# A change to a kernel

A Trainium2 kernel in Tile for eight cores. Each change is traced through the code before it is run; then its result is given, and at the end why.

## The inputs

From the reference program:

~~~python
kernel_name = 'mk_decoder_preln_d1_seqx_r8_7b2801'
~~~

The reference program's inputs, by name, type and shape, before any split over the cores:

~~~text
x: bfloat16 [128, 64, 128]
ctx_1024: bfloat16 [128, 64, 128]
L0_attn_Wq: bfloat16 [128, 128]
L0_attn_Wk: bfloat16 [8, 128]
L0_attn_Wv: bfloat16 [8, 128]
L0_xattn_Wi0: bfloat16 [512, 256]
L0_xattn_Wh0: bfloat16 [512, 128]
L0_xattn_bi0: bfloat16 [512]
L0_xattn_bh0: bfloat16 [512]
L0_xattn_Wi1: bfloat16 [512, 128]
L0_xattn_Wh1: bfloat16 [512, 128]
L0_xattn_bi1: bfloat16 [512]
L0_xattn_bh1: bfloat16 [512]
L0_xattn_Wq: bfloat16 [128, 128]
L0_xattn_Wo: bfloat16 [128, 256]
L0_xattn_bo: bfloat16 [128]
L0_ffn_router_W: bfloat16 [128, 8]
L0_ffn_router_b: bfloat16 [8]
L0_ffn_W1: bfloat16 [8, 128, 512]
L0_ffn_b1: bfloat16 [8, 512]
L0_ffn_W2: bfloat16 [8, 512, 128]
L0_ffn_b2: bfloat16 [8, 128]
~~~

## The kernel

This version passes the check below.

~~~python
import bisect
import heapq
from contextlib import ExitStack
import numpy as np
import ml_dtypes
import concourse.bass as bass
import concourse.tile as tile
from concourse import mybir
BF = mybir.dt.bfloat16
F32 = mybir.dt.float32
AF = mybir.ActivationFunctionType
OP = mybir.AluOpType
AX = mybir.AxisListType
NEG = -1e30
LO, HI = 1e-30, 1e30
LATE = 2050.0
MOE4 = 4
NB = 16
NG = 2
GB = NB // NG
T = 64
TQ = 8
NC_ = T // TQ
SEGS = [(t, 8) for t in range(0, 56, 8)] + [(56, 4), (60, 2), (62, 1), (63, 1)]
NS = len(SEGS)
SHARD = ("core_a", "core_b", "hbm")
PSUM = "P:"
def input_shard_spec():
    return {"x": (SHARD, None, None), "ctx_1024": (SHARD, None, None)}
def _constants():
    p = np.arange(128)
    eye = np.eye(128)
    cols = {}
    cols["I1"] = eye
    cols["I05"] = 0.5 * eye
    cols["I025"] = 0.25 * eye
    cols["C"] = eye - 1.0 / 128
    cols["ONE"] = np.ones((128, 128))
    sub = eye.copy()
    sub[127, :] = -1
    sub[:, 127] = 0
    cols["SUB"] = sub
    bt = np.zeros((128, 128))
    bt[16, :64] = 1
    bt[17, 64:] = 1
    cols["BT"] = bt
    n = GB
    a = np.zeros((128, 6 * n))
    b = np.zeros((128, 5 * n))
    for g in range(4):
        v = 1.0 if g == 2 else 0.5
        s = slice(g * n, g * n + n)
        for r in (g, g + 4):
            (a if g < 3 else b)[r, s] = v
            (b if g < 3 else a)[8 + r, s] = v
    a[18, 4 * n + 1 :: 2] = 1
    b[16, 4 * n + 1 :: 2] = NEG
    b[17, 4 * n :: 2] = NEG
    cols["OHA"] = a
    cols["OHB"] = b
    cols["M8"] = (p[:, None] // 8 == np.arange(16)[None, :]).astype(float)
    cols["TS"] = (p[:, None] % 8 == np.arange(8)[None, :]).astype(float)
    off, parts, o = {}, [], 0
    for k, v in cols.items():
        off[k] = (o, o + v.shape[1])
        o += v.shape[1]
        parts.append(v)
    return np.concatenate(parts, 1).astype(ml_dtypes.bfloat16), off
class Op:
    __slots__ = ("eng", "fn", "hold", "lat", "deps", "start", "idx", "alt", "crit", "t0", "w")
class Sched:
    def __init__(self):
        self.reset()
    def reset(self):
        self.ops = []
        self.lastw = {}
        self.reads = {}
        self.acc = {}
    def add(self, alts, r=(), w=()):
        o = Op()
        o.alt = alts
        o.eng, o.fn, o.hold, o.lat = alts[0]
        o.start = None
        o.crit = False
        o.w = w
        o.t0 = 0.0
        o.idx = len(self.ops)
        deps = {}
        def dep(d, war):
            deps[d] = min(deps.get(d, 1), 1 if war else 0)
        for k in r:
            if not k.startswith(PSUM) and k in self.lastw:
                dep(self.lastw[k], False)
        for k in w:
            if not k.startswith(PSUM):
                if k in self.lastw:
                    dep(self.lastw[k], False)
                for x in self.reads.get(k, ()):
                    dep(x, True)
        for k, wr in [(k, False) for k in r] + [(k, True) for k in w]:
            if k.startswith(PSUM):
                for x, xw in self.acc.get(k, ()):
                    if x is not o and (wr or xw):
                        dep(x, not xw)
                self.acc.setdefault(k, []).append((o, wr))
                if wr and len(self.acc[k]) > 1 and o.eng != "PE":
                    pass
                self._trim(k, o)
        for k in r:
            if not k.startswith(PSUM):
                self.reads.setdefault(k, []).append(o)
        for k in w:
            if not k.startswith(PSUM):
                self.lastw[k] = o
                self.reads[k] = []
        o.deps = list(deps.items())
        self.ops.append(o)
        return o
    def _trim(self, k, o):
        a = self.acc[k]
        if len(a) > 64:
            self.acc[k] = a[-64:]
    @staticmethod
    def ready(o, eng, slack=0.0):
        t = 0.0
        for d, war in o.deps:
            if d.eng == eng:
                s = d.start + (d.hold if war or eng == "PE" else d.lat)
            elif war:
                s = d.start + d.hold + 110 + slack
            else:
                s = d.start + d.lat + slack
            if s > t:
                t = s
        return t
    def run_chain(self, ops, t0):
        free = {}
        nextcrit = {}
        todo = {id(o) for o in ops}
        users = {}
        left = {}
        heap = []
        for o in ops:
            n = 0
            for d, _ in o.deps:
                if id(d) in todo:
                    users.setdefault(id(d), []).append(o)
                    n += 1
            left[id(o)] = n
            if not n:
                self.push(heap, nextcrit, max(t0, self.ready(o, o.eng)), o)
        while heap:
            t, i, o = heapq.heappop(heap)
            if o.t0 > t:
                heapq.heappush(heap, (o.t0, i, o))
                continue
            f = free.get(o.eng, t0)
            if f > t + 1e-6:
                heapq.heappush(heap, (f, i, o))
                continue
            nc_ = nextcrit.setdefault(o.eng, [])
            if o.crit:
                nc_.remove((o.start, o.idx))
            elif nc_ and nc_[0][0] < t + o.hold - 5:
                heapq.heappush(heap, (max(nc_[0][0], t) + 1, i, o))
                continue
            o.start = t
            free[o.eng] = t + o.hold
            for u in users.get(id(o), ()):
                left[id(u)] -= 1
                if not left[id(u)]:
                    self.push(heap, nextcrit, max(t0, self.ready(u, u.eng)), u)
        self.tl = {}
        for o in sorted(ops, key=lambda o: o.start):
            self.tl.setdefault(o.eng, []).append((o.start, o.start + o.hold))
    @staticmethod
    def push(heap, nextcrit, t, o):
        heapq.heappush(heap, (t, o.idx, o))
        if o.crit:
            o.start = t
            bisect.insort(nextcrit.setdefault(o.eng, []), (t, o.idx))
    def backfill(self, ops, t0, slack=40.0):
        for o in ops:
            best = None
            for eng, fn, hold, lat in o.alt:
                tl = self.tl.setdefault(eng, [])
                t = max(t0, self.ready(o, eng, slack))
                for d, _ in o.deps:
                    if d.eng == eng:
                        t = max(t, d.start + d.hold)
                i = bisect.bisect_left(tl, (t, 0.0))
                if i and tl[i - 1][1] > t:
                    t = tl[i - 1][1]
                while i < len(tl) and tl[i][0] < t + hold + 5:
                    t = max(t, tl[i][1])
                    i += 1
                if best is None or t + lat < best[0]:
                    best = (t + lat, t, i, eng, fn, hold, lat)
            _, t, i, o.eng, o.fn, o.hold, o.lat = best
            o.start = t
            self.tl[o.eng].insert(i, (t, t + o.hold))
    def emit(self, ops):
        for o in sorted(ops, key=lambda o: (o.start, o.idx)):
            o.fn()
def kernel(tc, ins, outs):
    K(tc, ins, outs).run()
class K:
    def __init__(self, tc, ins, outs):
        self.tc, self.nc, self.ins, self.out = tc, tc.nc, ins, outs[0]
        self.S = Sched()
        self.now = True
        self.safe = False
        self.bufs = {}
    def rec(self, alts, r, w, crit=False):
        if self.now:
            alts[self.rr % len(alts)][1]()
            self.rr += 1
        else:
            o = self.S.add(alts, r, w)
            o.crit = crit
    rr = 0
    def mm(self, out, lhsT, rhs, start, r=(), w=(), n=None, small=False, crit=False):
        n = n or int(np.prod(rhs.shape[1:]))
        hold = max(27.0, 0.834 * n) + (110 if small else 0)
        fn = lambda: self.nc.tensor.matmul(out, lhsT=lhsT, rhs=rhs, start=start, stop=True, skip_group_check=True)
        self.rec([("PE", fn, hold, hold + 183)], r, w, crit)
    def act(self, out, in_, func, r=(), w=(), n=None, sb=0, crit=False, post=152, **kw):
        n = n or int(np.prod(in_.shape[1:]))
        hold = 52 + 0.834 * n + (42 if sb else 0) + (93 if "accum_out" in kw else 0)
        self.rec([self._act(out, in_, func, hold, post, **kw)], r, w, crit)
    def _act(self, out, in_, func, hold, post=172, **kw):
        return ("ACT", lambda: self.nc.scalar.activation(out, in_, func, **kw), hold, hold + post)
    def dve(self, fn, r=(), w=(), n=0, hold=None, crit=False, post=135):
        hold = hold if hold is not None else 68 + 1.042 * n
        self.rec([("DVE", lambda: fn(self.nc.vector), hold, hold + post)], r, w, crit)
    def pool(self, fn, hold, r=(), w=()):
        self.rec([("POOL", lambda: fn(self.nc.gpsimd), hold, hold + 200)], r, w)
    def evac(self, out, in_, r=(), w=(), relu=False):
        n = int(np.prod(in_.shape[1:]))
        if n == 256 and not self.now:
            for h in range(2):
                s = slice(128 * h, 128 * h + 128)
                self.evac(out[:, s], in_[:, s], r, [f"{k}_{h}" for k in w], relu)
            return
        ha, hd = 52 + 0.834 * n, 68 + 1.042 * n
        a = self._act(out, in_, AF.Relu if relu else AF.Copy, ha)
        if relu:
            f = lambda: self.nc.vector.tensor_scalar(out, in_, 0.0, None, OP.max)
        else:
            f = lambda: self.nc.vector.tensor_copy(out, in_)
        self.rec([a, ("DVE", f, hd, hd + 150)], r, w)
    def half(self, k, col):
        return f"{k}_{col // 128}"
    def buf(self, name, shape, dt, k=2):
        l, i = self.bufs.get(name, ([], 0))
        if len(l) < k:
            l.append(self.per.tile(list(shape), dt, name=f"{name}_{len(l)}"))
        self.bufs[name] = (l, i + 1)
        return l[i % k], f"{name}_{i % k}"
    def bank(self):
        b = self.banks[self.bi % len(self.banks)]
        self.bi += 1
        return self.B[b], f"{PSUM}{b}"
    def ps(self):
        return self.bank()[0]
    def run(self):
        tc = self.tc
        with tc.sbuf_pool(name="per", bufs=1) as per, tc.psum_pool(name="pp", bufs=1) as pp:
            self.per = per
            self.B = [pp.tile([128, 512], F32, name=f"bank{i}") for i in range(8)]
            self.banks, self.bi = list(range(8)), 0
            self.load()
            self.weights()
            self.ln1()
            self.alloc()
            with tc.manual_schedule(engines={mybir.EngineType.PE}):
                self.attn_chunk(0)
            self.now = False
            S = self.S
            for t in range(T):
                for g in range(NG):
                    n0 = len(S.ops)
                    self.step(t, g)
                    for o in S.ops[n0:]:
                        o.t0 = LATE * g
            chain = list(S.ops)
            S.run_chain(chain, 0.0)
            n0 = len(S.ops)
            self.banks, self.bi = list(range(2 * NG + 1, 8)), 0
            for c in range(1, NC_):
                self.banks, self.bi = [4, 5], 0
                self.attn_chunk(c)
            self.banks, self.bi = [6, 7], 0
            self.moe_weights()
            self.check_sums(NC_)
            for k in range(NS):
                if k == MOE4:
                    self.banks = [4, 5, 6, 7]
                self.moe_seg(k)
                self.gather(k)
            S.backfill(S.ops[n0:], 0.0)
            for k in range(NS):
                print(k, [round(o.start / 1e3, 1) for o in S.ops if f"Y{k}" in o.w], "from", round([o for o in S.ops if f"a1_{SEGS[k][0] + SEGS[k][1] - 1}" in o.w][0].start / 1e3, 1))
            print([(k, round(o.start / 1e3, 1)) for o in S.ops for k in o.w if k[:4] == "xn2_"])
            with tc.manual_schedule():
                S.emit(S.ops)
            self.now = True
            self.fallback()
    def load(self):
        nc, per, ins = self.nc, self.per, self.ins
        S, A = nc.sync, nc.scalar
        x, ctx = ins["x"], ins["ctx_1024"]
        self.x_sb = per.tile([128, 8, 128], BF, name="x_sb")
        self.ctx = per.tile([128, 8, 128], BF, name="ctx")
        f = lambda a: a[:, :, :].rearrange("(n j) t d -> (j t) n d", j=2)
        arr, off = _constants()
        cd = nc.inline_tensor(arr, name="consts")
        ct = per.tile([128, arr.shape[1]], BF, name="ct")
        for j in range(2):
            (S if j == 0 else A).dma_start(out=self.x_sb[64 * j : 64 * j + 64], in_=x[:, :, :].rearrange("(n j) t d -> j t n d", j=2)[j])
        S.dma_start(out=ct[:], in_=cd[:, :])
        self.c = {k: ct[:, a:b] for k, (a, b) in off.items()}
        def w(name, shape, ap, eng):
            t = per.tile(shape, BF, name=name)
            eng.dma_start(out=t[:], in_=ap)
            return t
        self.wq = w("wq", [128, 128], ins["L0_attn_Wq"][:, :], A)
        self.wk = w("wk", [8, 128], ins["L0_attn_Wk"][:, :], S)
        self.wv = w("wv", [8, 128], ins["L0_attn_Wv"][:, :], S)
        g = lambda k: ins[k][:, :].rearrange("(g p) i -> p g i", p=128)
        for j in range(2):
            S.dma_start(out=self.ctx[64 * j : 64 * j + 64], in_=ctx[:, :, :].rearrange("(n j) t d -> j t n d", j=2)[j])
        self.wi0 = w("wi0", [128, 4, 256], g("L0_xattn_Wi0"), S)
        self.wh0 = w("wh0", [128, 4, 128], g("L0_xattn_Wh0"), S)
        self.wi1 = w("wi1", [128, 4, 128], g("L0_xattn_Wi1"), S)
        self.wh1 = w("wh1", [128, 4, 128], g("L0_xattn_Wh1"), S)
        self.wqx = w("wqx", [128, 128], ins["L0_xattn_Wq"][:, :], S)
        self.wo = w("wo", [128, 256], ins["L0_xattn_Wo"][:, :], S)
        self.BT = per.tile([128, 128], BF, name="BT")
        nc.gpsimd.tensor_copy(self.BT[:], self.c["BT"])
        r = lambda k: ins[k][:].rearrange("(g p) -> g p", p=128)
        for i, k in enumerate(("bi0", "bh0", "bi1", "bh1")):
            S.dma_start(out=self.BT[4 * i : 4 * i + 4, :], in_=r("L0_xattn_" + k))
        S.dma_start(out=self.BT[18:19, :], in_=r("L0_xattn_bo"))
        self.wr = w("wr", [128, 8], ins["L0_ffn_router_W"][:, :], S)
        self.rb = per.tile([128, 8], BF, name="rb")
        S.dma_start(out=self.rb[:], in_=ins["L0_ffn_router_b"][:].unsqueeze(0).to_broadcast([128, 8]))
        self.w1 = w("w1", [128, 8, 512], ins["L0_ffn_W1"][:, :, :].rearrange("e d f -> d e f"), S)
        self.w2 = w("w2", [128, 8, 4, 128], ins["L0_ffn_W2"][:, :, :].rearrange("e (c f) d -> f e c d", f=128), S)
        self.b2 = per.tile([128, 8, 128], BF, name="b2")
        nc.gpsimd.memset(self.b2[:], 0.0)
        S.dma_start(out=self.b2[127:128], in_=ins["L0_ffn_b2"][:, :].unsqueeze(0))
        self.mhalf = per.tile([128, 8], F32, name="mhalf")
        nc.gpsimd.memset(self.mhalf[:], -0.5)
    def weights(self):
        nc, per, c = self.nc, self.per, self.c
        p = self.ps()
        self.mm(p[:, 0:128], self.wq[:], c["I1"], True)
        self.mm(p[:, 128:136], self.wk[:], c["I1"][0:8, 0:8], False)
        self.mm(p[:, 136:144], self.wv[:], c["I1"][0:8, 0:8], False)
        self.WqT = per.tile([128, 128], BF, name="WqT")
        self.WkR = per.tile([128, 16, 8], BF, name="WkR")
        self.WvT = per.tile([128, 8], BF, name="WvT")
        nc.scalar.activation(self.WqT[:], p[:, 0:128], AF.Copy)
        nc.vector.tensor_copy(self.WkR[:], p[:, 128:136].unsqueeze(1).to_broadcast([128, 16, 8]))
        nc.vector.tensor_copy(self.WvT[:], p[:, 136:144])
    def weights2(self):
        nc, per, c = self.nc, self.per, self.c
        def gates(src, lo, scale2, name):
            p = self.ps()
            for g in range(4):
                I = {(0, 1): "I05", (0, 0): "I1", (1, 1): "I025", (1, 0): "I05"}[(scale2, int(g != 2))]
                self.mm(p[:, g * 128 : g * 128 + 128], src[:, g, lo : lo + 128], c[I], g == 0)
            t = per.tile([128, 4, 128], BF, name=name)
            self.evac(t[:].rearrange("p a b -> p (a b)"), p[:])
            return t
        ctxT = per.tile([128, 1024], BF, name="ctxT")
        for h in range(2):
            p = self.ps()
            for k in range(4):
                self.mm(p[:, k * 128 : k * 128 + 128], self.ctx[:, 4 * h + k, :], c["I1"], k == 0)
            self.evac(ctxT[:, h * 512 : h * 512 + 512], p[:])
        self.Wx = gates(self.wi0, 0, 0, "WxT")
        self.Wa = gates(self.wi0, 128, 0, "WaT")
        self.Wh0 = gates(self.wh0, 0, 1, "Wh0T")
        self.Wi1 = gates(self.wi1, 0, 1, "Wi1T")
        self.Wh1 = gates(self.wh1, 0, 1, "Wh1T")
        p = self.ps()
        self.mm(p[:, 0:128], self.wo[:, 0:128], c["I1"], True)
        self.mm(p[:, 128:256], self.wo[:, 128:256], c["I05"], False)
        t = per.tile([128, 256], BF, name="WoT")
        nc.vector.tensor_copy(t[:], p[:, 0:256])
        self.WomT, self.WohT = t[:, 0:128], t[:, 128:256]
        p = self.ps()
        self.mm(p[:, 0:8], c["C"], self.wr[:], True)
        self.CC = per.tile([128, 136], BF, name="CC")
        nc.gpsimd.tensor_copy(self.CC[:, 0:128], c["C"])
        nc.vector.tensor_copy(self.CC[:, 128:136], p[:, 0:8])
        self.MT = per.tile([128, 8, 128], BF, name="MT")
        self.CW = per.tile([128, 8, 128], BF, name="CW")
        for h in range(2):
            p = self.ps()
            self.mm(p[:], self.wqx[:], ctxT[:, h * 512 : h * 512 + 512], True)
            nc.scalar.activation(self.MT[:, 4 * h : 4 * h + 4, :].rearrange("p a b -> p (a b)"), p[:], AF.Copy, scale=0.5)
            p = self.ps()
            for k in range(4):
                self.mm(p[:, k * 128 : k * 128 + 128], ctxT[:, (4 * h + k) * 128 : (4 * h + k + 1) * 128], self.WomT, k == 0)
            nc.vector.tensor_copy(self.CW[:, 4 * h : 4 * h + 4, :].rearrange("p a b -> p (a b)"), p[:])
    def ln1(self):
        nc, per, c = self.nc, self.per, self.c
        st = per.tile([128, 8, 6], F32, name="st")
        mv = per.tile([128, 8, 2], F32, name="mv")
        ve = per.tile([128, 8], F32, name="ve")
        rs = per.tile([128, 8], F32, name="rs")
        xn = per.tile([128, 8, 128], BF, name="xn")
        for n in range(8):
            nc.vector.bn_stats(st[:, n, :], self.x_sb[:, n, :])
        for n in range(8):
            nc.vector.bn_aggr(mv[:, n, :], st[:, n, :])
        nc.vector.tensor_scalar(ve[:], mv[:, :, 1], 1e-5, None, OP.add)
        nc.gpsimd.tensor_tensor(rs[:], ve[:], self.mhalf[:], OP.pow)
        for n in range(8):
            nc.vector.tensor_scalar(xn[:, n, :], self.x_sb[:, n, :], mv[:, n, 0:1], rs[:, n : n + 1], OP.subtract, OP.mult)
        self.xnT = per.tile([128, 1024], BF, name="xnT")
        for h in range(2):
            p = self.ps()
            for k in range(4):
                self.mm(p[:, k * 128 : k * 128 + 128], xn[:, 4 * h + k, :], c["I1"], k == 0)
            self.evac(self.xnT[:, h * 512 : h * 512 + 512], p[:])
        self.kr = per.tile([128, 8, 2, 128], BF, name="kr")
        nc.gpsimd.memset(self.kr[:], 0.0)
        for h in range(2):
            p = self.ps()
            self.mm(p[:], self.WkR[:].rearrange("p a b -> p (a b)"), self.xnT[:, h * 512 : h * 512 + 512], True)
            for j in range(2):
                self.evac(self.kr[:, 4 * h : 4 * h + 4, j, 64 * j : 64 * j + 64], p[:].rearrange("p (n j s) -> p n j s", n=4, j=2)[:, :, j])
        p = self.ps()
        for n in range(8):
            self.mm(p[:, n * 8 : n * 8 + 8], self.xnT[:, n * 128 : n * 128 + 128], self.WvT[:], n == 0)
        self.vb = per.tile([128, 8, 2, 9], BF, name="vb")
        nc.gpsimd.memset(self.vb[:], 0.0)
        pv = p[:, 0:64].rearrange("p (n v) -> p n v", v=8)
        for j in range(2):
            s = slice(64 * j, 64 * j + 64)
            nc.vector.tensor_copy(self.vb[s, :, j, 0:8], pv[s, :, :])
            nc.gpsimd.memset(self.vb[s, :, j, 8:9], 1.0)
    def alloc(self):
        nc, per = self.nc, self.per
        self.weights2()
        n = GB
        self.G = [[[per.tile([128, 4 * n], F32, name=f"G{l}{g}{i}") for i in range(2)] for g in range(NG)] for l in range(2)]
        self.O = [[per.tile([128, n], F32, name=f"O{l}{g}") for g in range(NG)] for l in range(2)]
        self.UV = [[per.tile([128, 2 * n], F32, name=f"UV{l}{g}") for g in range(NG)] for l in range(2)]
        self.H = [[[per.tile([128, n], BF, name=f"H{l}{g}{i}") for i in range(2)] for g in range(NG)] for l in range(2)]
        self.E = [per.tile([128, n], BF, name=f"E{g}") for g in range(NG)]
        for l in range(2):
            for g in range(NG):
                nc.gpsimd.memset(self.G[l][g][0][:, 3 * n : 4 * n], 0.0)
        self.RS = per.tile([128, T, 16, 2], F32, name="RS")
        nc.gpsimd.memset(self.RS[:], 0.0)
        self.AH = [per.tile([128, TQ, 16], BF, name=f"AH{c}") for c in range(NC_)]
        self.x2 = [per.tile([128, 128], F32, name=f"x2_{c}") for c in range(NC_)]
        self.xn2 = [per.tile([128, 128], BF, name=f"xn2_{c}") for c in range(NC_)]
        self.RC = per.tile([128, NC_, 16], F32, name="RC")
        self.Y = [per.tile([16 * SEGS[k][1], 128 + 2 * (k == NS - 1)], BF, name=f"Y{k}") for k in range(NS)]
        self.ev = [per.tile([16 * SEGS[k][1], 8, 128 + 2 * (k == NS - 1)], BF, name=f"every{k}") for k in range(NS)]
        self.mn = per.tile([128, NC_ + 1], F32, name="mn")
        self.mx = per.tile([128, NC_ + 1], F32, name="mx")
        self.eyef = per.tile([128, 128], F32, name="eyef")
        nc.gpsimd.tensor_copy(self.eyef[:], self.c["I1"])
        self.w1p = per.tile([128, 8, 512], BF, name="w1p")
    def attn_chunk(self, c):
        nc, C = self.nc, self.c
        t0 = c * TQ
        p, b = self.bank()
        xq = self.xnT[:].rearrange("p (b t) -> p b t", t=T)[:, :, t0 : t0 + TQ]
        self.mm(p[:, 0:128].rearrange("p (b t) -> p b t", t=TQ), self.WqT[:], xq, True, [], [b])
        q, kq = self.buf("q", [128, 128], BF)
        self.evac(q[:], p[:, 0:128], [b], [kq])
        qe, kqe = self.buf("qe", [128, 16, NB, TQ], BF)
        qf = qe[:].rearrange("p h b t -> p h (b t)")
        def expand(eng, a, b_):
            eng.tensor_tensor(
                qf[:, a:b_, :],
                q[:].unsqueeze(1).to_broadcast([128, b_ - a, 128]),
                C["M8"][:, a:b_].unsqueeze(2).to_broadcast([128, b_ - a, 128]),
                OP.mult,
            )
        if self.now:
            expand(nc.gpsimd, 0, 6)
            expand(nc.vector, 6, 16)
        else:
            for h in range(0, 16, 4):
                self.pool(lambda e, h=h: expand(e, h, h + 4), 1000, [kq], [f"{kqe}h{h}"])
        kqes = [f"{kqe}h{h}" for h in range(0, 16, 4)]
        E, kE = self.buf("E", [128, 8, 128], BF)
        for h in range(2):
            s, b = self.bank()
            for k in range(4):
                for j in range(2):
                    bb = 2 * (4 * h + k) + j
                    self.mm(
                        s[:, k * 128 : k * 128 + 128].rearrange("p (h t) -> p h t", t=TQ),
                        self.kr[:, 4 * h + k, j], qe[:, :, bb, :], k == 0 and j == 0, kqes, [b],
                    )
            for k in range(0, 4, 2):
                if self.safe:
                    for kk in (k, k + 1):
                        self.softmax_safe(s[:, kk * 128 : kk * 128 + 128], E[:, 4 * h + kk, :], True)
                    continue
                self.act(E[:, 4 * h + k : 4 * h + k + 2, :].rearrange("p a b -> p (a b)"), s[:, k * 128 : k * 128 + 256], AF.Exp, [b], [f"{kE}{h}{k}"], scale=8**-0.5)
        p, b = self.bank()
        for n in range(8):
            self.mm(p[:, n * 18 : n * 18 + 18], E[:, n, :], self.vb[:, n, :, :].rearrange("p j v -> p (j v)"), n == 0, [f"{kE}{n // 4}{n % 4 // 2 * 2}"], [b])
        pv = p[:, 0:144].rearrange("p (b v) -> p b v", v=9)
        rc = self.RC[:, c]
        self.dve(lambda e: e.reciprocal(rc, pv[:, :, 8]), [b], [f"RC{c}"], hold=170)
        o, ko = self.buf("o", [128, 16, 8], BF)
        self.dve(lambda e: e.tensor_tensor(o[:], pv[:, :, 0:8], rc.unsqueeze(2).to_broadcast([128, 16, 8]), OP.mult), [b, f"RC{c}"], [ko], n=128)
        oe, koe = self.buf("oe", [128, 16, 16, 8], BF)
        def expand2(eng, a, b_):
            eng.tensor_tensor(
                oe[:, a:b_],
                o[:, a:b_, :].unsqueeze(2).to_broadcast([128, b_ - a, 16, 8]),
                C["M8"].unsqueeze(1).unsqueeze(3).to_broadcast([128, b_ - a, 16, 8]),
                OP.mult,
            )
        if self.now:
            expand2(nc.gpsimd, 0, 6)
            expand2(nc.vector, 6, 16)
        else:
            for h in range(0, 16, 4):
                self.pool(lambda e, h=h: expand2(e, h, h + 4), 1000, [ko], [f"{koe}h{h}"])
        p, b_ = self.bank()
        px = p[:, 0:128].rearrange("p (t b) -> p t b", b=NB)
        for b in range(NB):
            n, j = b // 2, b % 2
            self.mm(px[:, :, b], oe[:, b, :, :].rearrange("p h v -> p (h v)"), C["TS"], b == 0, [f"{koe}h{b // 4 * 4}"], [b_])
            self.mm(px[:, :, b], self.x_sb[:, n, :], C["I1"][:, j * 64 + t0 : j * 64 + t0 + TQ], False, [], [b_])
        xb, kx = self.buf("x2b", [128, 128], BF)
        self.act(xb[:], p[:, 0:128], AF.Copy, [b_], [kx])
        self.evac(self.x2[c][:], p[:, 0:128], [b_], [f"x2_{c}"])
        p, b = self.bank()
        self.mm(p[:, 0:128], xb[:], C["C"], True, [kx], [b])
        xc, kc = self.buf("xc", [128, 128], BF)
        self.evac(xc[:], p[:, 0:128], [b], [kc])
        _, r, (_, kr) = self.rstd(p[:, 0:128], b)
        D, kD = self.buf("D", [128, 128], BF)
        self.dve(lambda e: e.tensor_scalar(D[:], C["I1"], r, None, OP.mult), [kr], [kD], hold=170)
        p2, b = self.bank()
        self.mm(p2[:, 0:128], xc[:], D[:], True, [kc, kD], [b])
        self.evac(self.xn2[c][:], p2[:, 0:128], [b], [f"xn2_{c}"])
    def softmax_safe(self, src, out, split):
        nc = self.nc
        W = src.shape[-1]
        a, _ = self.buf("sfa", [128, 128], F32)
        nc.vector.tensor_copy(a[:, 0:W], src)
        p = self.B[7][0:W, 0:128]
        nc.tensor.transpose(p, a[:, 0:W], self.eyef[:])
        m, _ = self.buf("sfm", [128, 2], F32)
        e, _ = self.buf("sfe", [128, 128], BF)
        if split:
            ph = p.rearrange("p (j k) -> p j k", j=2)
            nc.vector.tensor_reduce(m[0:W], ph, AX.X, OP.max)
            d, _ = self.buf("sfd", [128, 128], F32)
            nc.vector.tensor_tensor(d[0:W].rearrange("p (j k) -> p j k", j=2), ph, m[0:W].unsqueeze(2).to_broadcast([W, 2, 64]), OP.subtract)
            nc.scalar.activation(e[0:W], d[0:W], AF.Exp, scale=8**-0.5)
        else:
            nc.vector.tensor_reduce(m[0:W, 0:1], p, AX.X, OP.max, negate=True)
            nc.scalar.activation(e[0:W], p, AF.Exp, bias=m[0:W, 0:1])
        q = self.B[6][:, 0:W]
        self.mm(q, e[0:W], self.c["I1"][0:W, 0:W], True)
        nc.vector.tensor_copy(out, q)
    def check_sums(self, c):
        if c == NC_:
            src, k = self.RC[:].rearrange("p c b -> p (c b)"), [f"RC{i}" for i in range(NC_)]
        else:
            src = self.RS[:, c * TQ : c * TQ + TQ, :, 1]
            k = [f"RS{g}_{t}" for g in range(NG) for t in range(c * TQ, c * TQ + TQ)]
        ax = AX.X if c == NC_ else AX.XY
        self.dve(lambda e: e.tensor_reduce(self.mn[:, c : c + 1], src, ax, OP.min), k, [f"mn{c}"], n=128)
        self.dve(lambda e: e.tensor_reduce(self.mx[:, c : c + 1], src, ax, OP.max), k, [f"mx{c}"], n=128)
    def verdict(self):
        m, k = self.buf("vm", [128, 4], F32)
        ok, ko = self.buf("vo", [128, 1], BF)
        self.dve(lambda e: e.tensor_reduce(m[:, 0:1], self.mn[:], AX.X, OP.min), [f"mn{c}" for c in range(NC_ + 1)], [k], hold=80)
        self.dve(lambda e: e.tensor_reduce(m[:, 1:2], self.mx[:], AX.X, OP.max), [f"mx{c}" for c in range(NC_ + 1)], [k], hold=80)
        self.dve(lambda e: e.tensor_scalar(m[:, 2:3], m[:, 0:1], LO, None, OP.is_ge), [k], [k], hold=80)
        self.dve(lambda e: e.scalar_tensor_tensor(ok[:], m[:, 1:2], HI, m[:, 2:3], OP.is_le, OP.mult), [k], [ko], hold=80)
        p, b = self.bank()
        self.mm(p[:, 0:1], self.c["ONE"], ok[:], True, [ko], [b])
        Y = self.Y[NS - 1]
        n = Y.shape[0]
        self.dve(lambda e: e.tensor_copy(Y[:, 128:130], p[0:n, 0:1].to_broadcast([n, 2])), [b], ["verdict"], hold=80)
    def fallback(self):
        nc, tc = self.nc, self.tc
        cnt = self.per.tile([128, 1], F32, name="cnt")
        flag = self.per.tile([128, 1], mybir.dt.int32, name="flag")
        nc.vector.tensor_reduce(cnt[0:16], self.ev[NS - 1][0:16, :, 128], AX.X, OP.add)
        nc.vector.tensor_scalar(flag[0:16], cnt[0:16], 1023.5, None, OP.is_lt)
        bad = nc.values_load(flag[0:1, 0:1], min_val=0, max_val=1)
        with tc.If(bad > 0):
            with tc.manual_schedule():
                self.safe = True
                for l in range(2):
                    for g in range(NG):
                        nc.gpsimd.memset(self.G[l][g][0][:, 3 * GB : 4 * GB], 0.0)
                for c in range(NC_):
                    self.banks, self.bi = [4, 5], 0
                    self.attn_chunk(c)
                    for t in range(c * TQ, c * TQ + TQ):
                        for g in range(NG):
                            self.step(t, g)
                    self.banks, self.bi = [4, 5], 0
                    for k in range(NS):
                        if SEGS[k][0] // TQ == c:
                            self.moe_seg(k)
                            self.gather(k)
    def rstd(self, pc, b, n=128, u="a"):
        sq, k1 = self.buf(u + "sq", [128, 128], BF)
        ss, k2 = self.buf(u + "ss", [128, 1], F32)
        v, k3 = self.buf(u + "v", [128, 1], F32)
        r, k4 = self.buf(u + "r", [128, 1], F32)
        sq, ss, v, r = sq[0:n], ss[0:n], v[0:n], r[0:n]
        self.act(sq, pc, AF.Square, [b], [k1, k2], accum_out=ss)
        self.dve(lambda e: e.tensor_scalar(v, ss, 1.0 / 128, 1e-5, OP.mult, OP.add), [k2], [k3], hold=80)
        self.pool(lambda e: e.tensor_tensor(r, v, self.mhalf[0:n, 0:1], OP.pow), 510, [k3], [k4])
        return v, r, (k3, k4)
    def step(self, t, g):
        C, n = self.c, GB
        A, B = self.B[2 * g], self.B[2 * g + 1]
        kA, kB = f"{PSUM}{2 * g}", f"{PSUM}{2 * g + 1}"
        c, tt = divmod(t, TQ)
        lo = tt * 16 + g * n
        x = self.xn2[c][:, lo : lo + n]
        kx = f"xin{c}"
        ap = self.AH[(t - 1) // TQ][:, (t - 1) % TQ, g * n : g * n + n] if t else None
        kap = f"a{g}_{t - 1}"
        i, ip = t % 2, (t + 1) % 2
        H0, H1, H0p, H1p = self.H[0][g][i], self.H[1][g][i], self.H[0][g][ip], self.H[1][g][ip]
        kh = lambda l, j: f"H{l}{g}{j}"
        ua = A[:, 4 * n : 6 * n].rearrange("p (b k) -> p b k", k=2)
        sc = B[:, 4 * n : 5 * n]
        ss = B[:, 5 * n : 6 * n]
        so = B[:, 6 * n : 8 * n]
        col = lambda q: slice(q * n, q * n + n)
        ga = 3
        self.mm(A[:, 0 : 6 * n], self.BT[:], C["OHA"], True, [], [kA])
        for q in range(3):
            self.mm(A[:, col(q)], self.Wx[:, q, :], x, False, [kx], [kA])
        if t:
            for q in range(3):
                self.mm(A[:, col(q)], self.Wh0[:, q, :], H0p[:], False, [kh(0, ip)], [kA])
            for q in range(3):
                self.mm(A[:, col(q)], self.Wa[:, q, :], ap, False, [kap], [kA], crit=True)
        self.mm(B[:, 0 : 5 * n], self.BT[:], C["OHB"], True, [], [kB])
        self.mm(B[:, col(3)], self.Wx[:, ga, :], x, False, [kx], [kB])
        if t:
            self.mm(B[:, col(3)], self.Wh0[:, ga, :], H0p[:], False, [kh(0, ip)], [kB])
            self.mm(B[:, col(3)], self.Wa[:, ga, :], ap, False, [kap], [kB])
            for q in range(3):
                self.mm(B[:, col(q)], self.Wh1[:, q, :], H1p[:], False, [kh(1, ip)], [kB])
        self.cell(0, t, g, A, kA, B, kB)
        for q in range(3):
            self.mm(B[:, col(q)], self.Wi1[:, q, :], H0[:], False, [kh(0, i)], [kB], crit=True)
        if t:
            self.mm(A[:, col(3)], self.Wh1[:, ga, :], H1p[:], False, [kh(1, ip)], [kA])
        self.mm(A[:, col(3)], self.Wi1[:, ga, :], H0[:], False, [kh(0, i)], [kA])
        self.cell(1, t, g, B, kB, A, kA)
        for m in range(n // 2):
            s = slice(2 * m, 2 * m + 2)
            self.mm(sc[:, s], self.MT[:, g * (n // 2) + m, :], H1[:, s], False, [kh(1, i)], [kB], crit=True)
        self.mm(ua[:, :, 1], self.WohT, H1[:], False, [kh(1, i)], [kA])
        E = self.E[g]
        kE, kR = f"Er{g}", f"RS{g}_{t}"
        if self.safe:
            self.softmax_safe(sc, E[:], False)
        else:
            self.act(E[:], sc, AF.Exp, [kB], [kE], crit=True, post=174)
        self.mm(ss, C["ONE"], E[:], False, [kE], [kB], crit=True)
        for m in range(n // 2):
            s = slice(2 * m, 2 * m + 2)
            self.mm(ua[:, s, 0], self.CW[:, g * (n // 2) + m, :], E[:, s], False, [kE], [kA])
        RS = self.RS[:, t, g * n : g * n + n, :]
        self.dve(lambda e: e.reciprocal(RS[:, :, 1], ss), [kB], [kR], hold=34 + 8.3 * n, crit=True, post=206)
        self.dve(
            lambda e: e.tensor_tensor_scan(so, RS.rearrange("p b k -> p (b k)"), ua.rearrange("p b k -> p (b k)"), 0.0, OP.mult, OP.add),
            [kR, kA], [kB], hold=84 + 2 * n, crit=True,
        )
        self.act(self.AH[c][:, tt, g * n : g * n + n], so.rearrange("p (b k) -> p b k", k=2)[:, :, 1], AF.Tanh, [kB], [f"a{g}_{t}"], n=n, crit=True, post=174)
    def cell(self, l, t, g, X, kX, Y, kY):
        n = GB
        G, Gn, O, UV, H = self.G[l][g][t % 2], self.G[l][g][(t + 1) % 2], self.O[l][g], self.UV[l][g], self.H[l][g][t % 2]
        kG, kGc, kGn = f"G{l}{g}{t % 2}", f"Gc{l}{g}{t % 2}", f"Gc{l}{g}{(t + 1) % 2}"
        kO, kUV, kH = f"O{l}{g}", f"UV{l}{g}", f"H{l}{g}{t % 2}"
        c2, th = X[:, 8 * n : 9 * n], X[:, 9 * n : 10 * n]
        self.act(G[:, 0 : 3 * n], X[:, 0 : 3 * n], AF.Tanh, [kX], [kG], crit=True)
        self.act(O[:], Y[:, 3 * n : 4 * n], AF.Tanh, [kY], [kO])
        self.dve(lambda e: e.scalar_tensor_tensor(UV[:], G[:, 0 : 2 * n], 1.0, G[:, 2 * n : 4 * n], OP.add, OP.mult), [kG, kGc], [kUV], n=2 * n, crit=True)
        self.dve(lambda e: e.scalar_tensor_tensor(c2, UV[:, n : 2 * n], 0.5, UV[:, 0:n], OP.mult, OP.add), [kUV], [kX], n=n, crit=True)
        self.act(th, c2, AF.Tanh, [kX], [kX], scale=0.5, crit=True, post=137)
        self.dve(lambda e: e.scalar_tensor_tensor(Gn[:, 3 * n : 4 * n], UV[:, n : 2 * n], 0.5, UV[:, 0:n], OP.mult, OP.add), [kUV], [kGn], n=n)
        self.dve(lambda e: e.scalar_tensor_tensor(H[:], O[:], 1.0, th, OP.add, OP.mult), [kO, kX], [kH], n=n, crit=True, post=149)
    def moe_weights(self):
        nc, C = self.nc, self.c
        for e in range(8):
            p, b = self.bank()
            for h in range(2):
                s = slice(256 * h, 256 * h + 256)
                self.mm(p[:, s], C["SUB"], self.w1[:, e, s], h == 0, [], [b])
            for h in range(2):
                s = slice(256 * h, 256 * h + 256)
                self.evac(self.w1p[:, e, s], p[:, s], [b], [f"w1p{e}{h}"])
        ks = [f"w1p{e}{h}_{i}" for e in range(8) for h in range(2) for i in range(2)]
        fn = lambda: nc.sync.dma_start(out=self.w1p[127:128], in_=self.ins["L0_ffn_b1"][:, :].unsqueeze(0))
        self.rec([("SP", fn, 500, 3000)], [], ks)
    def moe_seg(self, k):
        nc, C = self.nc, self.c
        ts, nt = SEGS[k]
        last = k == NS - 1
        n = 16 * nt
        c, lo = ts // TQ, ts % TQ * 16
        if (ts + nt) % TQ == 0:
            self.check_sums(c)
            if last:
                self.verdict()
        x3, k3 = self.buf("x3", [128, 128], BF)
        x3 = x3[:, 0:n]
        ka = [f"a{g}_{t}" for g in range(NG) for t in range(ts, ts + nt)]
        self.dve(lambda e: e.tensor_tensor(x3, self.x2[c][:, lo : lo + n], self.AH[c][:].rearrange("p t b -> p (t b)")[:, lo : lo + n], OP.add), ka + [f"x2_{c}"], [k3], n=n)
        pf, b = self.bank()
        p = pf[0:n]
        self.mm(p[:, 0:136], x3, self.CC[:], True, [k3], [b])
        v, r, (kv, kr) = self.rstd(p[:, 0:128], b, n, "m")
        xc, kc = self.buf("mxc", [128, 128], BF)
        xc = xc[0:n]
        self.evac(xc[:, 0:127], p[:, 0:127], [b], [kc])
        self.dve(lambda e: e.tensor_scalar(xc[:, 127:128], v, r, None, OP.mult), [kr, kv], [kc + "s"], hold=130)
        sm = lambda name, w: (lambda q: (q[0][0:n], q[1]))(self.buf(name, [128, w], F32))
        lg, kl = sm("lg", 8)
        pl = p[:, 128:136]
        self.dve(lambda e: e.scalar_tensor_tensor(lg, pl, r, self.rb[0:n], OP.mult, OP.add), [b, kr], [kl], hold=130)
        nm, kn = sm("nm", 1)
        self.dve(lambda e: e.tensor_reduce(nm, lg, AX.X, OP.max, negate=True), [kl], [kn], hold=80)
        ex, kx = sm("ex", 8)
        se, ks = sm("se", 1)
        self.act(ex, lg, AF.Exp, [kl, kn], [kx, ks], sb=1, bias=nm, accum_out=se)
        eq, ke = sm("eq", 8)
        self.dve(lambda e: e.tensor_scalar(eq, lg, nm, 0.0, OP.add, OP.is_equal), [kl, kn], [ke], hold=130)
        cs, kcs = sm("cs", 8)
        self.dve(lambda e: e.tensor_tensor_scan(cs, eq, eq, 0.0, OP.add, OP.max), [ke], [kcs], hold=90)
        fi, kf = sm("fi", 8)
        self.dve(lambda e: e.scalar_tensor_tensor(fi, cs, 1.0, eq, OP.is_equal, OP.mult), [kcs, ke], [kf], hold=90)
        gt, kg = sm("gt", 1)
        self.dve(lambda e: e.reciprocal(gt, se), [ks], [kg], hold=80)
        gr, kgr = sm("gr", 8)
        self.dve(lambda e: e.tensor_scalar(gr, fi, gt, r, OP.mult, OP.mult), [kf, kg, kr], [kgr], hold=180)
        D, kD = self.buf("mD", [128, 1024], BF)
        D = D[0:n, 0 : 8 * n].rearrange("p (e t) -> p e t", e=8)
        def diag(eng, a, b_):
            eng.tensor_tensor(D[:, a:b_], C["I1"][0:n, 0:n].unsqueeze(1).to_broadcast([n, b_ - a, n]), gr[:, a:b_].unsqueeze(2).to_broadcast([n, b_ - a, n]), OP.mult)
        ee = min(8, 256 // n)
        for a in range(0, 8, ee):
            w = ee * n
            self.rec(
                [("DVE", lambda a=a: diag(nc.vector, a, a + ee), 68 + w * 1.05, 218 + w * 1.05), ("POOL", lambda a=a: diag(nc.gpsimd, a, a + ee), 100 + 2 * w, 300 + 2 * w)],
                [kgr], [f"{kD}{a}"],
            )
        xe, kxe = self.buf("xe", [128, 1024], BF)
        xe = xe[:, 0 : 8 * n].rearrange("p (e t) -> p e t", e=8)
        for h in range(0, 8, 2 * ee):
            p, b = self.bank()
            for a in range(0, min(2 * ee, 8), ee):
                s = slice(a * n, a * n + ee * n)
                self.mm(p[:, s], xc, D[:, h + a : h + a + ee].rearrange("p e t -> p (e t)"), a == 0, [kc, kc + "s", f"{kD}{h + a}"], [b])
            for a in range(0, min(2 * ee, 8), ee):
                s = slice(a * n, a * n + ee * n)
                self.evac(xe[:, h + a : h + a + ee].rearrange("p e t -> p (e t)"), p[:, s], [b], [f"{kxe}{h + a}" + "_0" * (ee * n < 256)])
        hh, kh = self.buf("h", [128, 4096], BF)
        hh = hh[:, 0 : 32 * n]
        eb = 128 // n
        for e0 in range(0, 8, eb):
            p, b = self.bank()
            for e in range(e0, e0 + eb):
                for f in range(4):
                    q = (e - e0) * 4 + f
                    self.mm(p[:, q * n : q * n + n], self.w1p[:, e, f * 128 : f * 128 + 128], xe[:, e, :], q == 0, [self.half(f"{kxe}{e // ee * ee}", e % ee * n), f"w1p{e}{f // 2}_{f % 2}"], [b])
            for a in range(2):
                s0 = e0 * 4 * n + 256 * a
                self.evac(hh[:, s0 : s0 + 256], p[:, 256 * a : 256 * a + 256], [b], [f"{kh}{s0}"], relu=True)
        Y = self.Y[k]
        p, b = self.bank()
        wide = n >= 64
        y = p[0:n, 0:128] if wide else p[:, 0:n]
        self.mm(y, *((x3, C["I1"]) if wide else (C["I1"], x3)), True, [k3], [b])
        for e in range(8):
            kxx = self.half(f"{kxe}{e // ee * ee}", e % ee * n)
            self.mm(y, *((xe[:, e, :], self.b2[:, e, :]) if wide else (self.b2[:, e, :], xe[:, e, :])), False, [kxx], [b])
        for e in range(8):
            for f in range(4):
                q = (e * 4 + f) * n
                l, r_ = hh[:, q : q + n], self.w2[:, e, f, :]
                self.mm(y, *((l, r_) if wide else (r_, l)), False, [self.half(f"{kh}{q // 256 * 256}", q % 256)], [b])
        if not wide:
            yt, ky = self.buf("yt", [128, 32], BF)
            yt = yt[:, 0:n]
            self.evac(yt, y, [b], [ky])
            p, b = self.bank()
            y = p[0:n, 0:128]
            self.mm(y, yt, C["I1"], True, [ky], [b])
        self.evac(Y[:, 0:128], y, [b], [f"Y{k}"])
    def gather(self, k):
        nc, tc = self.nc, self.tc
        ts, nt = SEGS[k]
        ev = self.ev[k]
        def enter():
            self.cc = tc.collective(replica_groups=[list(range(8))], shared_outs=[ev[:]], sems=1)
            self.cch = self.cc.__enter__()
        def send():
            cc = self.cch
            (recv,) = cc.sems
            inc = cc.remote_dma_broadcast_einops(ev[:], self.Y[k][:], remote_sem=recv, repeat="R p f -> S p R f")
            cc.wait_inc(recv, inc, acquire=[ev[:]])
            self.cc.__exit__(None, None, None)
        self.rec([("POOL", enter, 700, 800)], [], ["cc"])
        self.rec([("POOL", send, 200, 6000)], [f"Y{k}"] + (["verdict"] if k == NS - 1 else []), ["cc", f"ev{k}"])
        o = self.out[:, :, :].rearrange("(r b) t d -> t b r d", b=NB)
        for t in range(nt):
            fn = lambda t=t: nc.sync.dma_start(out=o[ts + t], in_=ev[t * 16 : t * 16 + 16, :, 0:128])
            self.rec([("SP", fn, 600, 2000)], [f"ev{k}"], [])
~~~

## The check

Each version is built for the chip and then run in the instruction-level simulator with its race detector on. The run must end, and the outputs must be finite and agree with the reference within bounds. A version can fail by a data race, a semaphore race, a deadlock, NaN or inf, wrong values, a read of memory that it has not written, or a refusal by the build. The simulator fills memory that was never written with NaN and refuses most reads of bytes that still belong to an earlier tile. Tile gives a tile its slot at its first write; tiles of one tag take their slots in the order in which the code first writes them, while other ready work may be reordered; a deadlock over slots is found when the kernel is built. The race detector takes semaphore waits and drains, with what follows from them, as order. Queue order serves between TensorE's matmuls and transposes, except in the row-tile case below; on another engine it does not order a compute instruction's write after an earlier compute instruction's read, whatever the distance. It also counts as data races, when nothing orders them, two engines on one PSUM bank and 32-partition quadrant, reads included; two matmuls from different row tiles of one tiling mode into one bank and quadrant; and two Pool instructions in which different Q7 cores both read or both write the same 16 partitions, the cores being counted from each operand's start partition. A wait on an engine's compute instruction covers its earlier compute instructions. Most reads of SBUF or PSUM bytes last written under another tensor's name are refused, padding included.

## Change 1, to the kernel above

~~~diff
--- before.py
+++ after.py
@@ -21,7 +21,7 @@
 T = 64
 TQ = 8
 NC_ = T // TQ
-SEGS = [(t, 8) for t in range(0, 56, 8)] + [(56, 4), (60, 2), (62, 1), (63, 1)]
+SEGS = [(t, 8) for t in range(0, 56, 8)] + [(56, 4), (60, 2), (62, 2)]
 NS = len(SEGS)
 SHARD = ("core_a", "core_b", "hbm")
 PSUM = "P:"
@@ -219,6 +219,7 @@
             o = self.S.add(alts, r, w)
             o.crit = crit
     rr = 0
+    front = None
     def mm(self, out, lhsT, rhs, start, r=(), w=(), n=None, small=False, crit=False):
         n = n or int(np.prod(rhs.shape[1:]))
         hold = max(27.0, 0.834 * n) + (110 if small else 0)
@@ -257,9 +258,12 @@
             l.append(self.per.tile(list(shape), dt, name=f"{name}_{len(l)}"))
         self.bufs[name] = (l, i + 1)
         return l[i % k], f"{name}_{i % k}"
-    def bank(self):
-        b = self.banks[self.bi % len(self.banks)]
-        self.bi += 1
+    def bank(self, front=False):
+        if front and self.front is not None:
+            b = self.front
+        else:
+            b = self.banks[self.bi % len(self.banks)]
+            self.bi += 1
         return self.B[b], f"{PSUM}{b}"
     def ps(self):
         return self.bank()[0]
@@ -294,8 +298,10 @@
             self.moe_weights()
             self.check_sums(NC_)
             for k in range(NS):
-                if k == MOE4:
-                    self.banks = [4, 5, 6, 7]
+                if k >= MOE4:
+                    self.front, self.banks = 4, [5, 6, 7]
+                if k == NS - 1:
+                    self.front, self.banks = 0, [1, 2, 3]
                 self.moe_seg(k)
                 self.gather(k)
             S.backfill(S.ops[n0:], 0.0)
@@ -602,6 +608,7 @@
         with tc.If(bad > 0):
             with tc.manual_schedule():
                 self.safe = True
+                self.front = None
                 for l in range(2):
                     for g in range(NG):
                         nc.gpsimd.memset(self.G[l][g][0][:, 3 * GB : 4 * GB], 0.0)
@@ -619,13 +626,11 @@
     def rstd(self, pc, b, n=128, u="a"):
         sq, k1 = self.buf(u + "sq", [128, 128], BF)
         ss, k2 = self.buf(u + "ss", [128, 1], F32)
-        v, k3 = self.buf(u + "v", [128, 1], F32)
         r, k4 = self.buf(u + "r", [128, 1], F32)
-        sq, ss, v, r = sq[0:n], ss[0:n], v[0:n], r[0:n]
-        self.act(sq, pc, AF.Square, [b], [k1, k2], accum_out=ss)
-        self.dve(lambda e: e.tensor_scalar(v, ss, 1.0 / 128, 1e-5, OP.mult, OP.add), [k2], [k3], hold=80)
-        self.pool(lambda e: e.tensor_tensor(r, v, self.mhalf[0:n, 0:1], OP.pow), 510, [k3], [k4])
-        return v, r, (k3, k4)
+        sq, ss, r = sq[0:n], ss[0:n], r[0:n]
+        self.act(sq, pc, AF.Square, [b], [k1, k2], accum_out=ss, scale=128**-0.5)
+        self.pool(lambda e: e.tensor_scalar(r, ss, 1e-5, -0.5, OP.add, OP.pow), 510, [k2], [k4])
+        return ss, r, (k2, k4)
     def step(self, t, g):
         C, n = self.c, GB
         A, B = self.B[2 * g], self.B[2 * g + 1]
@@ -727,15 +732,15 @@
         x3, k3 = self.buf("x3", [128, 128], BF)
         x3 = x3[:, 0:n]
         ka = [f"a{g}_{t}" for g in range(NG) for t in range(ts, ts + nt)]
-        self.dve(lambda e: e.tensor_tensor(x3, self.x2[c][:, lo : lo + n], self.AH[c][:].rearrange("p t b -> p (t b)")[:, lo : lo + n], OP.add), ka + [f"x2_{c}"], [k3], n=n)
-        pf, b = self.bank()
+        self.dve(lambda e: e.tensor_tensor(x3, self.x2[c][:, lo : lo + n], self.AH[c][:].rearrange("p t b -> p (t b)")[:, lo : lo + n], OP.add), ka + [f"x2_{c}"], [k3, f"x3s{k}"], n=n)
+        pf, b = self.bank(True)
         p = pf[0:n]
         self.mm(p[:, 0:136], x3, self.CC[:], True, [k3], [b])
         v, r, (kv, kr) = self.rstd(p[:, 0:128], b, n, "m")
         xc, kc = self.buf("mxc", [128, 128], BF)
         xc = xc[0:n]
         self.evac(xc[:, 0:127], p[:, 0:127], [b], [kc])
-        self.dve(lambda e: e.tensor_scalar(xc[:, 127:128], v, r, None, OP.mult), [kr, kv], [kc + "s"], hold=130)
+        self.dve(lambda e: e.scalar_tensor_tensor(xc[:, 127:128], v, 1e-5, r, OP.add, OP.mult), [kr, kv], [kc + "s"], hold=80)
         sm = lambda name, w: (lambda q: (q[0][0:n], q[1]))(self.buf(name, [128, w], F32))
         lg, kl = sm("lg", 8)
         pl = p[:, 128:136]
@@ -753,26 +758,29 @@
         self.dve(lambda e: e.scalar_tensor_tensor(fi, cs, 1.0, eq, OP.is_equal, OP.mult), [kcs, ke], [kf], hold=90)
         gt, kg = sm("gt", 1)
         self.dve(lambda e: e.reciprocal(gt, se), [ks], [kg], hold=80)
-        gr, kgr = sm("gr", 8)
-        self.dve(lambda e: e.tensor_scalar(gr, fi, gt, r, OP.mult, OP.mult), [kf, kg, kr], [kgr], hold=180)
+        gr, kgr = sm("gr", 1)
+        self.dve(lambda e: e.tensor_tensor(gr, gt, r, OP.mult), [kg, kr], [kgr], hold=80)
         D, kD = self.buf("mD", [128, 1024], BF)
         D = D[0:n, 0 : 8 * n].rearrange("p (e t) -> p e t", e=8)
-        def diag(eng, a, b_):
-            eng.tensor_tensor(D[:, a:b_], C["I1"][0:n, 0:n].unsqueeze(1).to_broadcast([n, b_ - a, n]), gr[:, a:b_].unsqueeze(2).to_broadcast([n, b_ - a, n]), OP.mult)
         ee = min(8, 256 // n)
-        for a in range(0, 8, ee):
-            w = ee * n
-            self.rec(
-                [("DVE", lambda a=a: diag(nc.vector, a, a + ee), 68 + w * 1.05, 218 + w * 1.05), ("POOL", lambda a=a: diag(nc.gpsimd, a, a + ee), 100 + 2 * w, 300 + 2 * w)],
-                [kgr], [f"{kD}{a}"],
-            )
+        if n == 128:
+            for a in range(8):
+                fn = lambda e, a=a: e.tensor_scalar(D[:, a], C["I1"], fi[:, a : a + 1], gr, OP.mult, OP.mult)
+                self.rec([("DVE", lambda fn=fn: fn(nc.vector), 200, 340), ("POOL", lambda fn=fn: fn(nc.gpsimd), 360, 560)], [kgr, kf], [f"{kD}{a}"])
+        else:
+            fg, kfg = sm("fg", 8)
+            self.dve(lambda e: e.tensor_scalar(fg, fi, gr, None, OP.mult), [kf, kgr], [kfg], hold=130)
+            for a in range(0, 8, 128 // n):
+                b_ = a + 128 // n
+                fn = lambda e, a=a, b_=b_: e.tensor_tensor(D[:, a:b_], C["I1"][0:n, 0:n].unsqueeze(1).to_broadcast([n, b_ - a, n]), fg[:, a:b_].unsqueeze(2).to_broadcast([n, b_ - a, n]), OP.mult)
+                self.rec([("DVE", lambda fn=fn: fn(nc.vector), 205, 340), ("POOL", lambda fn=fn: fn(nc.gpsimd), 380, 580)], [kfg], [f"{kD}{x}" for x in range(a, b_)])
         xe, kxe = self.buf("xe", [128, 1024], BF)
         xe = xe[:, 0 : 8 * n].rearrange("p (e t) -> p e t", e=8)
         for h in range(0, 8, 2 * ee):
             p, b = self.bank()
             for a in range(0, min(2 * ee, 8), ee):
                 s = slice(a * n, a * n + ee * n)
-                self.mm(p[:, s], xc, D[:, h + a : h + a + ee].rearrange("p e t -> p (e t)"), a == 0, [kc, kc + "s", f"{kD}{h + a}"], [b])
+                self.mm(p[:, s], xc, D[:, h + a : h + a + ee].rearrange("p e t -> p (e t)"), a == 0, [kc, kc + "s"] + [f"{kD}{x}" for x in range(h + a, h + a + ee)], [b])
             for a in range(0, min(2 * ee, 8), ee):
                 s = slice(a * n, a * n + ee * n)
                 self.evac(xe[:, h + a : h + a + ee].rearrange("p e t -> p (e t)"), p[:, s], [b], [f"{kxe}{h + a}" + "_0" * (ee * n < 256)])
@@ -790,7 +798,7 @@
                 self.evac(hh[:, s0 : s0 + 256], p[:, 256 * a : 256 * a + 256], [b], [f"{kh}{s0}"], relu=True)
         Y = self.Y[k]
         p, b = self.bank()
-        wide = n >= 64
+        wide = n == 128
         y = p[0:n, 0:128] if wide else p[:, 0:n]
         self.mm(y, *((x3, C["I1"]) if wide else (C["I1"], x3)), True, [k3], [b])
         for e in range(8):
@@ -802,7 +810,7 @@
                 l, r_ = hh[:, q : q + n], self.w2[:, e, f, :]
                 self.mm(y, *((l, r_) if wide else (r_, l)), False, [self.half(f"{kh}{q // 256 * 256}", q % 256)], [b])
         if not wide:
-            yt, ky = self.buf("yt", [128, 32], BF)
+            yt, ky = self.buf("yt", [128, 64], BF)
             yt = yt[:, 0:n]
             self.evac(yt, y, [b], [ky])
             p, b = self.bank()
@@ -822,8 +830,8 @@
             inc = cc.remote_dma_broadcast_einops(ev[:], self.Y[k][:], remote_sem=recv, repeat="R p f -> S p R f")
             cc.wait_inc(recv, inc, acquire=[ev[:]])
             self.cc.__exit__(None, None, None)
-        self.rec([("POOL", enter, 700, 800)], [], ["cc"])
-        self.rec([("POOL", send, 200, 6000)], [f"Y{k}"] + (["verdict"] if k == NS - 1 else []), ["cc", f"ev{k}"])
+        self.rec([("POOL", enter, 700, 800)], [f"x3s{k}"], ["cc"])
+        self.rec([("POOL", send, 200, 2500)], ["cc", f"Y{k}"] + (["verdict"] if k == NS - 1 else []), [f"ev{k}"])
         o = self.out[:, :, :].rearrange("(r b) t d -> t b r d", b=NB)
         for t in range(nt):
             fn = lambda t=t: nc.sync.dma_start(out=o[ts + t], in_=ev[t * 16 : t * 16 + 16, :, 0:128])
~~~

### Trace

1. Hunks in order.
 - SEGS ends in (62,2) instead of (62,1),(63,1). NS falls from 11 to 10; this touches the Y, ev and verdict shapes.
 - `front` plus `bank(front=False)` sets one PSUM bank aside.
 - `run`: k>=4 takes front 4 with banks 5,6,7; k=9 takes front 0 with banks 1,2,3.
 - `fallback` clears `front`.
 - `rstd`: Square with `scale=128**-0.5`, then one Pool `tensor_scalar` add/pow; the tile v is gone.
 - `moe_seg`: extra key x3s, front bank, new column 127, gr of width 1, D built in two ways, wide only at n=128, yt 64 wide.
 - `gather`: enter reads x3s{k}; send reads cc instead of writing it, with latency 2500.

2. Segment shapes. k=0..6 have n=128, k=7 n=64, k=8 and k=9 n=32. `(ts + nt) % TQ == 0` holds for k=0..6 and for 62+2=64, so `check_sums` fills mn/mx columns 0..7, and `check_sums(NC_)` fills column 8. Y[9] is [32,130] and ev[9] is [32,8,130]. Verdict copies `p[0:n, 0:1]` with n=32 into columns 128:130, from a matmul that wrote all 128 partitions. Fallback reads `ev[NS-1][0:16, :, 128]`: 8 values of 128 sum to 1024 against 1023.5. The output loop for k=9 writes t=62,63 from ev rows 0:16 and 16:32. Every time step is written once.

3. Is the rstd arithmetic still the same? Square yields x²/128, so ss is the mean square. r = (ss+1e-5)^-0.5. The returned v is now ss without epsilon, and column 127 becomes `(v + 1e-5) * r`, which adds it back. D holds fi·gt·r, so row 127 of xe is (ss+eps)·r·r·gt = gt, the factor b2 needs. The attention caller takes only r and kr. The values agree.

4. Are the new operands legal? The Pool `tensor_scalar` reads and writes SBUF fp32 with immediates, and the code already runs `OP.pow` on Pool in tensor_tensor form. The Trainium skill does not say whether pow in the second slot of a Pool tensor_scalar is accepted; nothing printed refuses it. `scalar_tensor_tensor` has both inputs in SBUF from partition 0. The n=128 D op has two pointer scalars, `fi[:, a:a+1]` and gr, both F32. The Trainium skill's VectorE page requires two [P,1] scalars to share a dtype, and they do. No Pool form touches PSUM.

5. Does D get fully written, under the keys that its reader names? n=128: a=0..7 each write `D[:, a]` of 128x128; the matmul pairs (h+a) 0,2,4,6 read keys {0,1},{2,3},{4,5},{6,7}. n=64: steps of 2, a=0,2,4,6; ee=4, matmuls read 0..3 and 4..7. n=32: a=0 and 4 write four experts each; ee=8, one matmul reads 0..7. Each read column has a writer before it in the order.

6. The mD slot is shared by segments of different n, so keys name different bytes. Could segment 7 overwrite what segment 5 still reads? Segment 7 keys 2,3 write columns 128..255, which are segment 5's expert 1. Sched puts that write after segment 5's matmul on keys 2,3, and that matmul follows the one on 0,1 because both write one PSUM bank. With smaller n a key names lower bytes, whose reader is earlier. Segment 9 against 7: keys 0..3 at columns 0..127, segment 7's keys 0,1, read by its first matmul. Emission keeps the right order.

7. xe and h at n=32. The xe evac is 256 wide, split into `kxe0_0` and `kxe0_1`; `half(..., e*32)` gives _0 for e=0..3 and _1 for e=4..7. eb=4, so e0=0,4; the 16 products of 32 columns fill 512 floats, one bank. s0 = 0,256,512,768; 32n=1024 columns are all written. This shape already served k=8.

8. n=64 is now transposed: `y = p[:, 0:64]`, matmul (I1, x3) gives [d, token]; (b2, xe) and (w2, hh) have K=128 and 64 columns. yt is [128,64], then lhsT=yt gives [64,128] in `p[0:n, 0:128]`. The first matmul of each group has start=True and the others follow in the same bank. Shapes agree.

9. Front banks. For k=4..8 bank 4 was used by attention chunks and is used by each segment's pf. In Sched, `_trim` keeps 64 accesses per bank; an older read is still covered, because a later retained writer started after it. pf is read by Square, the xc evac and lg; the next segment's matmul on bank 4 writes it and so waits for those reads. Tile's dependency on the bank then turns emission order into waits.

10. Banks 0..3 for k=9 are the chain's own. Could verdict or pf clear written-bits of a live recurrence group? x3 needs a0_62..a1_63. The verdict matmul takes whichever of 1,2,3 the rotation gives, and its `[b]` key puts it after that bank's last chain accesses, among them the tanh read of `so`. The bank-0 pf matmul comes after the t=63 scan that reads `ua`. PE start=True clears only that bank's quadrants, and no later step uses them. In the fallback `front = None`, banks 4,5 rotate, and steps use 0..3 with 6,7 for the safe softmax; nothing else comes between.

11. Collective order. enter_k writes cc; send_k reads cc, so it follows enter_k; enter_{k+1} writes cc and depends both on enter_k and, as WAR, on send_k. All are Pool ops, so emission stays enter, send, enter, send with one `self.cc` alive at a time. Only the estimated gap shrinks, from 6000 to 200. Could x3s make a cross-core cycle? x3 of k depends on local compute only, and all eight cores emit one order, so each core's send precedes its own wait for k. The inside of `tc.collective` is not printed. The out DMA reads `ev{k}`, is emitted after send, and has `acquire=[ev[:]]` behind it. For k=9 send also reads "verdict" and Y9.

12. Closures: the D lambdas bind a, b_ and fn by default arguments; fi, gr, fg, D, v and r are not rebound later in the call. SBUF shrinks by one Y and one ev (over 2 KiB), and yt/fg add little.

13. Weighing: no fault found. The riskiest new access is segment 9's use of banks 0..3 under the recurrence; `self.acc.get(k, ())` in `add` closes it by making those matmuls depend on the chain's last reads. What is left is acceptance of Pool's add/pow tensor_scalar and the unseen collective. The forecast is that the version passes.

Verdict before the run: it passes the check (chance of passing: 85 in 100).

### Result

The version was refused by the build.

~~~text
AssertionError: tensor_scalar on nc.gpsimd: op0=add and op1=pow must each be one of bypass, add, subtract, mult, max, min, is_equal, is_gt, is_ge, is_le, is_lt, the Pool engine's TENSOR_SCALAR op set (neuron-cc: NCC_IXCG966 "Instruction engine check failed (Pool)"; a bit-vector op pair is a Vector-engine-only form there, NCC_IBIR766). not_equal and the bit-vector ops run on nc.vector.tensor_scalar; divide, pow, mod and abs_max on neither engine's tensor_scalar
~~~

## Trying a fix

The build refuses a `tensor_scalar` on `nc.gpsimd`: op0=add is in the list that the message prints for Pool, op1=pow is not, and it adds that neither engine's `tensor_scalar` takes pow. The change merged two instructions of `rstd` into `e.tensor_scalar(r, ss, 1e-5, -0.5, OP.add, OP.pow)`; trace step 4 left its acceptance open. Before, a Vector `tensor_scalar` made `v` and a Pool `tensor_tensor` raised it to `self.mhalf`. A repair can supply ss + 1e-5 in a tile and take the power by `tensor_tensor`, the form that `ln1` also uses. Moving the merged form to Vector would be refused too. The scaled Square and the returned `ss` can stay, so column 127 still adds 1e-5 once. The other new Pool `tensor_scalar`, in the n == 128 branch, uses mult and mult, both listed.

~~~diff
--- before.py
+++ after.py
@@ -630,5 +630,8 @@
         sq, ss, r = sq[0:n], ss[0:n], r[0:n]
         self.act(sq, pc, AF.Square, [b], [k1, k2], accum_out=ss, scale=128**-0.5)
-        self.pool(lambda e: e.tensor_scalar(r, ss, 1e-5, -0.5, OP.add, OP.pow), 510, [k2], [k4])
+        v, k3 = self.buf(u + "v", [128, 1], F32)
+        v = v[0:n]
+        self.dve(lambda e: e.tensor_scalar(v, ss, 1e-5, None, OP.add), [k2], [k3], hold=80)
+        self.pool(lambda e: e.tensor_tensor(r, v, self.mhalf[0:n, 0:1], OP.pow), 510, [k3], [k4])
         return ss, r, (k2, k4)
     def step(self, t, g):
~~~

Pool again runs the power as `tensor_tensor`, which the passing version built, and Vector only adds 1e-5. Keys k2, k3 and k4 order Square, add and power, and the returned `ss` suits the column 127 line. Two small F32 tiles per prefix come back, as many as before the change. The risk is a second fault that the refusal hid: segment 9's banks 0 to 3, the two-pointer Pool form, or the reordered collective keys. None showed in the code, so passing is likely. Chance of passing: 83 in 100.

The patched version passed the check.

The patched version passed, which confirms that `rstd` builds with the split power and that the outputs agree within the check's bounds. That 1e-5 is added once for column 127 follows from the code; the pass alone need not show so small a term. The version was not run on a chip. The patch cures the fault for the check. It gives up the merged add and power, so one Vector instruction and the tile `v` return. The scaled Square and the change's other hunks stay, though no run tested any of them alone. No other place needs mending.

## Why change 1 failed

Legality here belongs to the instruction and its engine, not to the operation alone: each operation of a Pool `tensor_scalar` must be in the set that the message prints, and that message is the source of the rule. Before the change `rstd` was protected because the power was a Pool `tensor_tensor` with its exponent in `self.mhalf`, and only the multiply and add went through a Vector `tensor_scalar`.

The message does not name the call. The first is likely the one in `attn_chunk(0)`, where `self.now` is still true and `rec` runs the lambda at once.

On a chip. The build refuses this version, so no program exists and nothing reaches a chip.

The trace in hindsight. Step 4 met the deciding line and let it pass. It wrote that nothing printed refuses pow in the second slot of a Pool `tensor_scalar`, and leaned on "the code already runs `OP.pow` on Pool in tensor_tensor form". That carries legality from one instruction to another and rests on the absence of a rule. Step 13 named the same doubt and still forecast a pass.

The printed code did carry a warning: `mhalf` is a whole tile, filled by `memset` with -0.5, used for a power that an immediate would otherwise express, and both `ln1` and the old `rstd` split off the add on VectorE. No line of the kernel before the change ran pow in a `tensor_scalar`.

Step 3 holds, and the patched version relies on it: `ss` without epsilon is still what `rstd` returns.

Step 11 speaks of a core's "own wait for k" as if it stood in the queue; `cc.wait_inc`, by default, executes nothing itself, and later accesses to `ev` wait for the arrivals. Step 6 traced only keys 2 and 3 of segment 7 and keys 0 to 3 of segment 9, too few for its general claim. The patched version leaves both places alone, and it passed.

To carry over. When a change fuses two operations into one `tensor_scalar`, check each operation against that instruction's own set on that engine: on Pool, pow in `tensor_tensor` does not make pow legal in `tensor_scalar`. A constant tile kept only to feed such an operation is a reason to doubt the immediate form.
